# A change to a kernel

A Trainium2 kernel in Tile. Each change is traced through the code before it is run; then its result is given, and at the end why.

## The inputs

From the reference program:

~~~python
kernel_name = 'mk_xattn_ffn_d1_seqx_r4_6fd75a'
~~~

The reference program's inputs, by name, type and shape:

~~~text
x: float32 [1, 2048, 256]
ctx_1024: float32 [1, 1601, 256]
mask_BxS2_bk0: bool [1, 1601]
L0_xattn_ln_x_g: float32 [256]
L0_xattn_ln_x_b: float32 [256]
L0_xattn_ln_l_g: float32 [256]
L0_xattn_ln_l_b: float32 [256]
L0_xattn_q_gamma: float32 [64]
L0_xattn_k_gamma: float32 [64]
L0_xattn_W_q: float32 [256, 256]
L0_xattn_W_kv: float32 [256, 512]
L0_xattn_W_out: float32 [256, 256]
L0_xattn_b_out: float32 [256]
L0_ffn_w1: float32 [1024, 256]
L0_ffn_conv_w: float32 [1024, 1, 3]
L0_ffn_conv_b: float32 [1024]
L0_ffn_w2: float32 [256, 1024]
~~~

## The kernel

This version passes the check below.

~~~python
from contextlib import ExitStack
import concourse.bass as bass
import concourse.tile as tile
from concourse import mybir
from concourse.bass import ts
from concourse.masks import make_identity
from concourse._compat import with_exitstack
F32 = mybir.dt.float32
BF16 = mybir.dt.bfloat16
U8 = mybir.dt.uint8
AF = mybir.ActivationFunctionType
ALU = mybir.AluOpType
AX = mybir.AxisListType
PSUM = bass.MemoryType.PSUM
P = 128
FMAX = 3.4028234663852886e38
MAGIC = 12582912.0
LN_EPS = 1e-5
RMS_EPS = 1e-8
QUANT_EPS = 1e-5
@with_exitstack
def kernel_body(
    ctx: ExitStack,
    tc: tile.TileContext,
    x: bass.AP,
    latent_ctx: bass.AP,
    mask: bass.AP,
    ln_x_g: bass.AP,
    ln_x_b: bass.AP,
    ln_l_g: bass.AP,
    ln_l_b: bass.AP,
    q_gamma: bass.AP,
    k_gamma: bass.AP,
    w_q: bass.AP,
    w_kv: bass.AP,
    w_out: bass.AP,
    b_out: bass.AP,
    w1: bass.AP,
    conv_w: bass.AP,
    conv_b: bass.AP,
    w2: bass.AP,
    out: bass.AP,
):
    nc = tc.nc
    _, NL, D = x.shape
    NX = latent_ctx.shape[1]
    DH = q_gamma.shape[0]
    H = D // DH
    NPAIR = H * DH // P
    ND = D // P
    HID = w1.shape[0]
    NH = HID // P
    NQB = NL // P
    G = 256
    QPG = G // P
    NG = NL // G
    QW = 512
    NU = NL // QW
    NSUB = QW // P
    assert QW == 512 and NSUB * D == NPAIR * QW
    assert D == 256 and NPAIR == 2 and NL % 512 == 0
    x_t = x.rearrange("o (n p) d -> p (o n) d", p=P)
    out_t = out.rearrange("o (n p) d -> p (o n) d", p=P)
    NCB = (NX + P - 1) // P
    NLB = NL // P
    NKB = NCB + NLB
    NK = NKB * P
    const = ctx.enter_context(tc.tile_pool(name="const", bufs=1))
    sm = ctx.enter_context(tc.tile_pool(name="sm", bufs=4))
    ident = const.tile([P, P], F32, name="ident")
    make_identity(nc, ident)
    ident16 = const.tile([P, P], BF16, name="ident16")
    nc.vector.tensor_copy(ident16, ident)
    ones = const.tile([P, P], F32, name="ones")
    nc.gpsimd.memset(ones, 1.0)
    ones16 = const.tile([P, P], BF16, name="ones16")
    nc.vector.memset(ones16, 1.0)
    neg_half = const.tile([P, 2 * H], F32, name="neg_half")
    nc.gpsimd.memset(neg_half, -0.5)
    def inverse_root(x, floor, op, rows, shape, gpsimd=nc.gpsimd):
        gpsimd.tensor_scalar(x, x, floor, None, op)
        e = neg_half[:rows, : shape[-1]] if len(shape) == 1 else neg_half[
            :rows, : shape[0] * shape[1]
        ].rearrange("p (a b) -> p a b", a=shape[0])
        gpsimd.tensor_tensor(x, x, e, ALU.pow)
    wo_sb = const.tile([P, ND, D], F32, name="wo_sb")
    bo_sb = const.tile([P, D], F32, name="bo_sb")
    w1T = const.tile([P, ND, HID], BF16, name="w1T")
    w2T = const.tile([P, NH, D], BF16, name="w2T")
    cw_sb = const.tile([P, NH, 3], F32, name="cw_sb")
    cb_sb = const.tile([P, NH], F32, name="cb_sb")
    w_mean = const.tile([P, 2], F32, name="w_mean")
    maskc = const.tile([P, NCB], F32, name="maskc")
    xq_all = const.tile([P, ND, NL + 2], BF16, name="xq_all")
    units1 = const.tile([P, NQB], F32, name="units1")
    for edge in (0, NL + 1):
        nc.gpsimd.memset(xq_all[:, :, edge : edge + 1], 0.0)
    q_un = [const.tile([P, NPAIR * QW], F32, name=f"q_un{g}") for g in range(NU)]
    qT = [t.rearrange("p (j q) -> p j q", j=NPAIR) for t in q_un]
    x1 = [q_un[qb // NSUB].rearrange("p (s d) -> p s d", d=D)[:, qb % NSUB, :] for qb in range(NQB)]
    NC = QW // 32
    sel = const.tile([P, NC], F32, name="sel")
    nc.vector.tensor_copy(sel, ident[:, 0:NC])
    for base in (32, 80, 112):
        nc.vector.tensor_tensor(sel, sel, ident[:, base : base + NC], ALU.add)
    second = const.tile([P, 1], F32, name="second")
    nc.vector.memset(second, 0.0)
    for base in (32, 96):
        nc.vector.memset(second[base : base + 32, :], -1.0)
    att = ExitStack()
    keys = att.enter_context(tc.tile_pool(name="keys", bufs=1))
    kT = keys.tile([P, NPAIR, NK], F32, name="kT")
    v_sb = keys.tile([P, NKB, D], F32, name="v_sb")
    if NX % P:
        nc.gpsimd.memset(kT[:, :, NX : NCB * P], 0.0)
        nc.gpsimd.memset(v_sb[:, NCB - 1, :], 0.0)
    ring = att.enter_context(tc.tile_pool(name="ring", bufs=NCB + 1))
    mxp = att.enter_context(tc.tile_pool(name="mxp", bufs=1))
    ps_1 = ctx.enter_context(tc.tile_pool(name="ps_1", bufs=1, space=PSUM))
    ps_b = att.enter_context(tc.tile_pool(name="ps_b", bufs=3, space=PSUM))
    ps_o = att.enter_context(tc.tile_pool(name="ps_o", bufs=1, space=PSUM))
    def big(name):
        return ps_b.tile([P, 2, 512], F32, tag="big", name=name)
    def bank(name, shape, dtype=F32):
        return ps_1.tile(shape, dtype, tag="bank", name=name)
    def halves(hh):
        return slice(hh * DH, (hh + 1) * DH)
    class InOrder:
        def __init__(self, engine):
            self.engine = engine
        def __getattr__(self, name):
            def call(*args, **kwargs):
                return tc.keep_in_program_order(getattr(self.engine, name)(*args, **kwargs))
            return call
    tensor, vector = InOrder(nc.tensor), InOrder(nc.vector)
    scalar, gpsimd = InOrder(nc.scalar), InOrder(nc.gpsimd)
    units = [(g, pr) for g in range(NU) for pr in range(NPAIR)]
    mxs, staged = {}, {}
    def raw_scores(u, j, st, start=True, tensor=tensor):
        g, pr = units[u]
        for hh in range(2):
            tensor.matmul(
                st[:, hh, :], kT[halves(hh), pr, ts(j, P)], qT[g][halves(hh), pr, :],
                start=start, stop=True,
            )
    def look_ahead(u, j):
        free = u == 0
        if u not in mxs:
            mxs[u] = mxp.tile([P, 2, NC, NKB], F32, tag="mxs", name="mxs")
        st = big("sa")
        raw_scores(u, j, st, tensor=nc.tensor if free else tensor)
        yield
        if j < NCB:
            sg = ring.tile([P, 2, QW], F32, tag="sg", name="sg")
            (nc.scalar if free else scalar).activation(
                sg, st, AF.Identity, bias=maskc[:, j : j + 1]
            )
            staged[u, j] = st = sg
        yield
        (nc.vector if free else vector).tensor_reduce(
            mxs[u][:, :, :, j], st.rearrange("p h (c i) -> p h c i", i=32), AX.X, ALU.max,
            apply_transpose=True,
        )
        yield
    with tc.tile_pool(name="pro", bufs=1, side="right") as pro, tc.tile_pool(
        name="pw", bufs=2, side="right"
    ) as pw:
        groups = [(True, a, 4, P) for a in range(0, NL, 512)]
        for a in range(0, NX, 512):
            n = min(512, NX - a)
            groups.append((False, a, n // P, P) if n >= P else (False, a, 1, n))
        order = [0] + list(range(NL // 512, len(groups))) + list(range(1, NL // 512))
        groups = [groups[i] for i in order]
        toks = {}
        def load(i):
            latent, t0, nb, rows = groups[i]
            t = pw.tile([P, 4, D], F32, tag="tok", name="tok", bufs=3)
            if latent:
                nc.sync.dma_start(t, x_t[:, t0 // P : t0 // P + 4, :])
            else:
                nc.sync.dma_start(
                    t[:rows, :nb, :],
                    latent_ctx[0, t0 : t0 + nb * rows, :].rearrange("(b p) d -> p b d", p=rows),
                )
            toks[i] = t
        load(0)
        load(1)
        def column(name, src):
            t = pro.tile([P, ND], F32, name=name)
            nc.scalar.dma_start(t, src.rearrange("(c p) -> p c", p=P))
            return t
        def head_column(name, src):
            t = pro.tile([P, 1], F32, name=name)
            for i in range(P // DH):
                nc.scalar.dma_start(t[i * DH : (i + 1) * DH, :], src.rearrange("(d o) -> d o", o=1))
            return t
        lg, lb = column("lg", ln_l_g), column("lb", ln_l_b)
        wkv_sb = pro.tile([P, ND, 2 * D], F32, name="wkv_sb")
        nc.scalar.dma_start(wkv_sb, w_kv.rearrange("(c p) o -> p c o", p=P))
        wq_sb = pro.tile([P, ND, D], F32, name="wq_sb")
        nc.scalar.dma_start(wq_sb, w_q.rearrange("(c p) o -> p c o", p=P))
        kg, qg = head_column("kg", k_gamma), head_column("qg", q_gamma)
        xg, xb = column("xg", ln_x_g), column("xb", ln_x_b)
        mask8c = pro.tile([P, NCB], U8, name="mask8c")
        nc.gpsimd.memset(mask8c, 0)
        full = NX // P
        nc.scalar.dma_start(mask8c[:, :full], mask[0, : full * P].rearrange("(j p) -> p j", p=P))
        if NX % P:
            nc.scalar.dma_start(
                mask8c[: NX % P, full : full + 1], mask[0, full * P :].rearrange("(p o) -> p o", o=1)
            )
        nc.sync.dma_start(wo_sb, w_out.rearrange("(c p) o -> p c o", p=P))
        nc.sync.dma_start(bo_sb, b_out.rearrange("(o d) -> o d", o=1).to_broadcast([P, D]))
        nc.sync.dma_start(cw_sb, conv_w.rearrange("(c p) o k -> p c (o k)", p=P))
        nc.sync.dma_start(cb_sb, conv_b.rearrange("(c p) -> p c", p=P))
        def normalize(i):
            latent, _, nb, rows = groups[i]
            t = toks[i]
            st = pw.tile([P, 4, 6], F32, tag="st", name="st")
            mv = pw.tile([P, 4, 2], F32, tag="mv", name="mv")
            rs = pw.tile([P, 4], F32, tag="rs", name="rs")
            for b in range(nb):
                nc.vector.bn_stats(st[:rows, b, :], t[:rows, b, :])
                nc.vector.bn_aggr(mv[:rows, b, :], st[:rows, b, :])
            r, v = rs[:rows, :nb], mv[:rows, :nb, 1]
            if latent:
                nc.vector.tensor_scalar(r, v, 1.0 + LN_EPS, None, ALU.mult)
                inverse_root(r, LN_EPS * LN_EPS, ALU.add, rows, (nb,))
            else:
                nc.vector.tensor_copy(r, v)
                inverse_root(r, LN_EPS, ALU.add, rows, (nb,))
            for b in range(nb):
                nc.vector.tensor_scalar(
                    t[:rows, b, :], t[:rows, b, :], mv[:rows, b, 0:1], rs[:rows, b : b + 1],
                    ALU.subtract, ALU.mult,
                )
        feats = {}
        def to_features(i):
            latent, _, nb, rows = groups[i]
            g, b_ = (lg, lb) if latent else (xg, xb)
            n = nb * rows
            t = toks.pop(i)
            feats[i] = pw.tile([P, ND, 512], F32, tag="feat", name="feat")
            tp = big("tp")
            for c in range(ND):
                for b in range(nb):
                    nc.tensor.transpose(
                        tp[:, c, b * rows : (b + 1) * rows], t[:rows, b, ts(c, P)],
                        ident[:rows, :rows],
                    )
                nc.scalar.activation(
                    feats[i][:, c, :n], tp[:, c, :n], AF.Identity,
                    bias=b_[:, c : c + 1], scale=g[:, c : c + 1],
                )
        later = []
        def head_norm(src, nb, rows, gamma, dst, then):
            raw = pw.tile([P, 2, D], F32, tag="raw", name="raw", bufs=4)
            sq = pw.tile([P, 2, D], F32, tag="sq", name="sq")
            ss = pw.tile([P, 2, H], F32, tag="ss", name="ss", bufs=4)
            nc.scalar.activation(sq[:rows, :nb, :], src, AF.Square, scale=DH ** -0.5)
            nc.scalar.copy(raw[:rows, :nb, :], src)
            nc.vector.tensor_reduce(
                ss[:rows, :nb, :], sq[:rows, :nb, :].rearrange("p b (h d) -> p b h d", d=DH),
                AX.X, ALU.add,
            )
            s = ss[:rows, :nb, :]
            inverse_root(s, RMS_EPS * RMS_EPS, ALU.max, rows, (nb, H))
            def finish():
                nn = pw.tile([P, 2, D], F32, tag="nn", name="nn")
                nc.vector.tensor_tensor(
                    nn[:rows, :nb, :].rearrange("p b (h d) -> p b h d", d=DH),
                    raw[:rows, :nb, :].rearrange("p b (h d) -> p b h d", d=DH),
                    s.unsqueeze(3).to_broadcast([rows, nb, H, DH]), ALU.mult,
                )
                tp = ps_o.tile([P, NPAIR, 2 * P], F32, tag="ot", name="tph")
                for b in range(nb):
                    for j in range(NPAIR):
                        nc.tensor.transpose(
                            tp[:, j, b * rows : (b + 1) * rows], nn[:rows, b, ts(j, P)],
                            ident[:rows, :rows],
                        )
                nc.scalar.activation(dst, tp[:, :, : nb * rows], AF.Copy, scale=gamma)
                then()
            later.append(finish)
        ready = []
        def project_kv(j, nb, rows, feat, c0):
            kv = big("kv")
            for b in range(nb):
                for c in range(ND):
                    nc.tensor.matmul(
                        kv[:rows, b, :], feat[:, c, c0 + b * rows : c0 + (b + 1) * rows],
                        wkv_sb[:, c, :], start=(c == 0), stop=(c == ND - 1),
                    )
            nc.scalar.copy(v_sb[:rows, j : j + nb, :], kv[:rows, :nb, D:])
            head_norm(
                kv[:rows, :nb, :D], nb, rows, kg, kT[:, :, j * P : j * P + nb * rows],
                lambda: ready.extend(range(j, j + nb)),
            )
        def project_q(qb, feat, c0):
            qp = bank("qp", [P, 2, D])
            for b in range(2):
                for c in range(ND):
                    nc.tensor.matmul(
                        qp[:, b, :], feat[:, c, c0 + b * P : c0 + (b + 1) * P], wq_sb[:, c, :],
                        start=(c == 0), stop=(c == ND - 1),
                    )
            g, s = divmod(qb, NSUB)
            head_norm(qp, 2, P, qg, qT[g][:, :, s * P : (s + 2) * P], lambda: None)
        def parts(i):
            latent, t0, nb, rows = groups[i]
            feat = feats.pop(i)
            if latent:
                for b in range(0, nb, 2):
                    yield lambda b=b: project_q(t0 // P + b, feat, b * P)
            for b in range(0, nb, 2):
                n = min(2, nb - b)
                j = t0 // P + b + (NCB if latent else 0)
                yield lambda j=j, n=n, b=b: project_kv(j, n, rows, feat, b * P)
        normalize(0)
        nc.vector.tensor_scalar(qg, qg, DH ** -0.5, None, ALU.mult)
        to_features(0)
        normalize(1)
        nc.vector.tensor_scalar(maskc, mask8c, FMAX, -FMAX, ALU.mult, ALU.add)
        for i in range(len(groups)):
            if i + 2 < len(groups):
                load(i + 2)
            for n, part in enumerate(parts(i)):
                part()
                if n == 0 and i + 1 < len(groups):
                    to_features(i + 1)
                    if i + 2 < len(groups):
                        normalize(i + 2)
                if len(later) > 2:
                    later.pop(0)()
                for _ in range(min(2, len(ready))):
                    list(look_ahead(0, ready.pop(0)))
        while later or ready:
            if later:
                later.pop(0)()
            if ready:
                list(look_ahead(0, ready.pop(0)))
    plan = {}
    def at(k, call, first=False):
        calls = plan.setdefault(k, [])
        calls.insert(0 if first else len(calls), call)
    def quant_scales(amax, n, vector=nc.vector):
        vector.tensor_scalar(amax, amax, QUANT_EPS, None, ALU.max)
        sc = sm.tile([P, QPG], F32, tag="qsc", name="qsc")
        vector.reciprocal(sc[:, :n], amax)
        vector.tensor_scalar(sc[:, :n], sc[:, :n], 127.0, None, ALU.mult)
        return sc
    def product_units(amax, i):
        vector.tensor_scalar(amax, amax, w_mean[:, i : i + 1], 1.0 / 127.0, ALU.mult, ALU.mult)
    def as_rows(cols, n):
        cm = sm.tile([P, QPG, P], F32, tag="cm", name="cm", bufs=2)
        for i in range(n):
            gpsimd.tensor_scalar(cm[:, i, :], ones, cols[:, i : i + 1], None, ALU.mult)
        return cm
    def repeat_rows(tp, cm):
        for i in range(QPG):
            tensor.transpose(tp[:, i, :], cm[:, i, :], ident)
    wk = ctx.enter_context(tc.tile_pool(name="wk", bufs=1, side="right"))
    ptp = ctx.enter_context(tc.tile_pool(name="ptp", bufs=5, side="right"))
    acp = ctx.enter_context(tc.tile_pool(name="acp", bufs=2, side="right"))
    with att:
        shifts = {}
        def column_maxima(u):
            m1 = sm.tile([P, 2 * NC], F32, tag="m1", name="m1", bufs=2)
            vector.tensor_reduce(
                m1, mxs.pop(u).rearrange("p h c j -> p (h c) j"), AX.X, ALU.max
            )
            m4 = sm.tile([P, 4, 2 * NC], F32, tag="m4", name="m4", bufs=2)
            vector.tensor_copy(m4, m1.unsqueeze(1).to_broadcast([P, 4, 2 * NC]))
            return m4
        def transpose_maxima(m4):
            tp = big("tpm")[:, 0, :P]
            tensor.transpose(tp, m4.rearrange("p a b -> p (a b)"), ident)
            return tp
        def row_maxima(tp):
            nm = sm.tile([P, 32], F32, tag="nm", name="nm", bufs=2)
            vector.tensor_reduce(
                nm, tp.rearrange("p (a i) -> p i a", a=4), AX.X, ALU.max, negate=True
            )
            hi = sm.tile([P, 32], BF16, tag="hi", name="hi", bufs=2)
            scalar.copy(hi, nm)
            return nm, hi
        def place_maxima(nm, hi):
            val = sm.tile([P, 32], F32, tag="val", name="val", bufs=2)
            vector.scalar_tensor_tensor(val, hi, second, nm, ALU.mult, ALU.add)
            rows = wk.tile([P, NC, 32], BF16, tag="rows", name="rows", bufs=2)
            vector.tensor_tensor(
                rows, val.unsqueeze(1).to_broadcast([P, NC, 32]),
                sel.unsqueeze(2).to_broadcast([P, NC, 32]), ALU.mult,
            )
            return rows.rearrange("p c i -> p (c i)")
        def shift(st, rows, stop):
            for hh in range(2):
                tensor.matmul(
                    st[:, hh, :], ones16[halves(hh), :], rows[halves(hh), :], start=True, stop=stop
                )
        def spread_shift(u, rows):
            st = big("sh")
            shift(st, rows, True)
            nb = wk.tile([P, 2, QW], F32, tag="nb", name="nb")
            scalar.copy(nb, st)
            shifts[u] = (rows, nb)
        def subtract(u, j):
            gpsimd.tensor_tensor(staged[u, j], staged[u, j], shifts[u][1], ALU.add)
        def again(u, j):
            st = big("st")
            shift(st, shifts[u][0], False)
            raw_scores(u, j, st, start=False)
            staged[u, j] = st
        def exponential(u, j):
            pt = ptp.tile([P, 2, QW], F32, tag="pt", name="pt")
            scalar.activation(pt, staged.pop((u, j)), AF.Exp)
            return pt
        def attend(u, j, pt, ot, first, last):
            g, pr = units[u]
            for hh in range(2):
                h = 2 * pr + hh
                tensor.matmul(
                    ot[halves(hh), :], v_sb[:, j, h * DH : (h + 1) * DH], pt[:, hh, :],
                    start=first, stop=last,
                )
        def by_vector(u, b, n):
            if b == NB - 1:
                return n == 1
            return n == 1 and (b % 3 == 1 or (u == len(units) - 1 and b > 0))
        def add_up(u, b, n, pt, sums):
            acc = sums[n % 2]
            if by_vector(u, b, n):
                vector.tensor_tensor(acc, acc, pt, ALU.add)
            elif b == NB - 1:
                gpsimd.tensor_tensor(acc, acc, pt, ALU.add)
            elif b == 0:
                gpsimd.dma_start(acc, pt)
            else:
                gpsimd.dma_start(acc, pt, accum_op=ALU.add)
        def finish_unit(k, ot, sums, dst):
            vector.tensor_copy(dst, ot)
            box = {}
            acc, acd = sums
            def join():
                gpsimd.tensor_tensor(acc, acc, acd, ALU.add)
            def denominators():
                box["dn"] = bank("dn", [P, QW])
                for hh in range(2):
                    tensor.matmul(
                        box["dn"][halves(hh), :], ones[:, :DH], acc[:, hh, :],
                        start=True, stop=True,
                    )
            def divide():
                vector.reciprocal(box["dn"], box["dn"])
                vector.tensor_tensor(dst, dst, box["dn"], ALU.mult)
            for n, call in ((0, join), (1, denominators), (2, divide)):
                at(k + n, call)
        def finish_block(k, qb, oT, sub):
            box = {}
            def project_out():
                box["po"] = bank("po", [P, D])
                for c in range(ND):
                    tensor.matmul(
                        box["po"], oT[:, c, ts(sub, P)], wo_sb[:, c, :],
                        start=(c == 0), stop=(c == ND - 1),
                    )
            def residual():
                vector.tensor_tensor(x1[qb], box["po"], x1[qb], ALU.add)
                st = sm.tile([P, 6], F32, tag="st3", name="st3")
                box["mv"] = sm.tile([P, 2], F32, tag="mv3", name="mv3")
                vector.bn_stats(st, x1[qb])
                vector.bn_aggr(box["mv"], st)
            def inverse_deviation():
                inverse_root(box["mv"][:, 1:2], LN_EPS, ALU.add, P, (1,), gpsimd)
            def normalize():
                box["y"] = wk.tile([P, D], F32, tag="y", name="y")
                vector.tensor_scalar(
                    box["y"], x1[qb], box["mv"][:, 0:1], box["mv"][:, 1:2], ALU.subtract, ALU.mult
                )
                vector.tensor_reduce(
                    units1[:, qb : qb + 1], box["y"], AX.X, ALU.max, apply_absolute_value=True
                )
                box["sc"] = quant_scales(units1[:, qb : qb + 1], 1, vector)
            def quantize():
                vector.tensor_scalar(box["y"], box["y"], box["sc"][:, 0:1], None, ALU.mult)
                box["yq"] = wk.tile([P, D], BF16, tag="yq", name="yq", bufs=2)
                vector.tensor_scalar(box["yq"], box["y"], MAGIC, -MAGIC, ALU.add, ALU.add)
            def transpose():
                box["tp"] = bank("tpq", [P, ND, P], BF16)
                for c in range(ND):
                    tensor.transpose(box["tp"][:, c, :], box["yq"][:, ts(c, P)], ident16)
            def spread():
                t0 = 1 + qb * P
                scalar.copy(xq_all[:, :, t0 : t0 + P], box["tp"])
            def bias():
                gpsimd.tensor_tensor(x1[qb], x1[qb], bo_sb, ALU.add)
            for n, call in (
                (-1, bias), (0, project_out), (1, residual), (1, inverse_deviation), (2, normalize),
                (3, quantize), (3, transpose), (4, spread),
            ):
                at(k + n, call, call in (residual, spread))
        def quantize_weight(src, i):
            w_sb, box = [], {}
            def load():
                for k in range(2):
                    t = ring.tile([P, 2 * QW], F32, tag="sg", name="w_sb")
                    nc.sync.dma_start(t.rearrange("p (a d) -> p a d", d=src.shape[2]), src[:, k])
                    w_sb.append(t)
            def sums():
                box["part"] = sm.tile([P, 2], F32, tag="part", name="part")
                for k in range(2):
                    vector.tensor_reduce(
                        box["part"][:, k : k + 1], w_sb[k], AX.X, ALU.add,
                        apply_absolute_value=True,
                    )
            def total():
                box["tot"] = bank("tot", [P, 1])
                for k in range(2):
                    tensor.matmul(
                        box["tot"], ones, box["part"][:, k : k + 1], start=(k == 0), stop=(k == 1)
                    )
            def mean():
                wm = w_mean[:, i : i + 1]
                vector.tensor_scalar(
                    wm, box["tot"], 1.0 / (D * HID), QUANT_EPS, ALU.mult, ALU.max
                )
                box["wr"] = sm.tile([P, 1], F32, tag="wr", name="wr")
                vector.reciprocal(box["wr"], wm)
                box["wi"] = ring.tile([P, 4 * QW], BF16, tag="sg", name="wi")
            def part(k):
                f = w_sb[k]
                vector.tensor_scalar(f, f, box["wr"], MAGIC, ALU.mult, ALU.add)
                vector.tensor_scalar(f, f, MAGIC + 1.0, MAGIC - 1.0, ALU.min, ALU.max)
                vector.tensor_scalar(box["wi"][:, ts(k, 2 * QW)], f, -MAGIC, None, ALU.add)
            return box, load, [sums, total, mean, lambda: part(0), lambda: part(1)]
        def transpose_w1(box, c):
            wi = box["wi"].rearrange("p (a d) -> p a d", a=NH)
            tp = bank("tw1", [P, HID], BF16)
            for a in range(NH):
                tensor.transpose(tp[:, ts(a, P)], wi[:, a, ts(c, P)], ident16)
            scalar.copy(w1T[:, c, :], tp)
        def transpose_w2(box, hf):
            wi = box["wi"].rearrange("p (a d) -> p a d", a=ND)
            tp = bank("tw2", [P, NH // 2, D], BF16)
            for i in range(NH // 2):
                for a in range(ND):
                    tensor.transpose(
                        tp[:, i, ts(a, P)], wi[:, a, ts(hf * (NH // 2) + i, P)], ident16
                    )
            scalar.copy(w2T[:, ts(hf, NH // 2), :], tp)
        def weight_tasks(k):
            box1, load1, rest1 = quantize_weight(w1.rearrange("(k a p) d -> p k a d", p=P, k=2), 0)
            box2, load2, rest2 = quantize_weight(w2.rearrange("(k a p) d -> p k a d", p=P, k=2), 1)
            calls = [load1, load2, *rest1[:2], *rest2[:1], rest1[2], rest2[1], *rest1[3:], *rest2[2:]]
            calls += [lambda c=c: transpose_w1(box1, c) for c in range(ND)]
            calls += [lambda c=c: transpose_w2(box2, c) for c in range(2)]
            for n, call in enumerate(calls):
                at(k + n // 2, call)
        assert NKB == 29 and NCB == 13
        beats = [[NCB + i, i] for i in range(NCB)] + [list(range(2 * NCB, NKB))]
        NB = len(beats)
        AHEAD = NCB - 2
        early = [[0, 1, 2]] + [[i + 2] for i in range(1, AHEAD)]
        latents = iter(range(NCB, NKB))
        for i in range(1, AHEAD):
            early[i] += [next(latents) for _ in range(1 if i in (2, 5, 7, 10) else 2)]
        assert next(latents, None) is None
        pts = {}
        def unit_beat(k):
            u, b = divmod(k, NB)
            return (u, b, beats[b]) if u < len(units) else (u, b, [])
        def subtract_all(k):
            u, _, blocks = unit_beat(k)
            for j in blocks:
                if j < NCB:
                    subtract(u, j)
        spread_shift(0, place_maxima(*row_maxima(transpose_maxima(column_maxima(0)))))
        subtract_all(0)
        subtract_all(1)
        for j in beats[0]:
            if j >= NCB:
                again(0, j)
            pts[0, j] = exponential(0, j)
        oT = mx = ot = sums = None
        for k in range(len(units) * NB):
            u, b, blocks = unit_beat(k)
            v, _, following = unit_beat(k + 1)
            g, pr = units[u]
            ahead = u + 1 < len(units)
            if b == 0:
                if pr == 0:
                    oT = wk.tile([P, NPAIR, QW], F32, tag="oT", name="oT")
                ot = ps_o.tile([P, QW], F32, tag="ot", name="ot")
                sums = [acp.tile([P, 2, QW], F32, tag=t, name=t) for t in ("acc", "acd")]
                if not ahead:
                    weight_tasks(k + 4)
            pieces = plan.pop(k, [])
            for n, j in enumerate(blocks):
                if not by_vector(u, b, n):
                    add_up(u, b, n, pts[u, j], sums)
            if ahead and b == AHEAD:
                mx = column_maxima(u + 1)
            for j in following:
                if j < NCB:
                    pts[v, j] = exponential(v, j)
            looks = [look_ahead(u + 1, j) for j in early[b]] if ahead and b < AHEAD else []
            for n in range(max(1, len(looks))):
                for part in looks[n : n + 1]:
                    list(part)
                if n == 0:
                    for j in following:
                        if j >= NCB:
                            again(v, j)
                            pts[v, j] = exponential(v, j)
            if ahead and b == AHEAD + 1:
                spread_shift(u + 1, mx)
            for call in pieces:
                call()
            for n, j in enumerate(blocks):
                attend(u, j, pts[u, j], ot, (b, n) == (0, 0), (b, n) == (NB - 1, len(blocks) - 1))
            for n, j in enumerate(blocks):
                if by_vector(u, b, n):
                    add_up(u, b, n, pts[u, j], sums)
                del pts[u, j]
            if ahead and b == AHEAD:
                mx = place_maxima(*row_maxima(transpose_maxima(mx)))
            subtract_all(k + 2)
            if b == NB - 1:
                finish_unit(k + 1, ot, sums, oT[:, pr, :])
                if pr == NPAIR - 1:
                    nc.sync.dma_start(
                        q_un[g].rearrange("p (s d) -> p s d", d=D), x_t[:, ts(g, NSUB), :]
                    )
                    for sub in range(NSUB):
                        finish_block(k + 5 + 2 * sub, g * NSUB + sub, oT, sub)
    fp = ctx.enter_context(tc.tile_pool(name="fp", bufs=2))
    ps_h = ctx.enter_context(tc.tile_pool(name="ps_h", bufs=2, space=PSUM))
    ps_f = ctx.enter_context(tc.tile_pool(name="ps_f", bufs=2, space=PSUM))
    ps_y = ctx.enter_context(tc.tile_pool(name="ps_y", bufs=1, space=PSUM))
    ib_all = fp.tile([P, NL + 2], F32, name="ib_all", bufs=1)
    for edge in (0, NL + 1):
        nc.gpsimd.memset(ib_all[:, edge : edge + 1], 0.0)
    NP = NH // 2
    groups_ = [{} for _ in range(NG)]
    chunk = {}
    def small(name):
        return ps_f.tile([P, QPG, P], F32, tag="small", name=name)
    def unit_rows(g):
        cols = units1[:, g * QPG : (g + 1) * QPG]
        product_units(cols, 0)
        groups_[g]["cm"] = as_rows(cols, QPG)
    def unit_spread(g):
        tb = small("tpu")
        repeat_rows(tb, groups_[g].pop("cm"))
        scalar.copy(ib_all[:, 1 + g * G : 1 + (g + 1) * G], tb.rearrange("p i t -> p (i t)"))
    def hidden(s):
        g, c = s // NP, s % NP * 2
        ph = ps_h.tile([P, 2, 512], F32, tag="ph", name="ph")
        for j in range(2):
            for k in range(ND):
                tensor.matmul(
                    ph[:, j, : G + 2], w1T[:, k, ts(c + j, P)],
                    xq_all[:, k, g * G : g * G + G + 2], start=(k == 0), stop=(k == ND - 1),
                )
        chunk[s] = {"ph": ph}
    def dequantize(s):
        t0 = s // NP * G
        h = fp.tile([P, 2, G + 2], F32, tag="h", name="h", bufs=3)
        vector.tensor_tensor(
            h, chunk[s].pop("ph")[:, :, : G + 2],
            ib_all[:, t0 : t0 + G + 2].unsqueeze(1).to_broadcast([P, 2, G + 2]), ALU.mult,
        )
        chunk[s]["h"] = h
    def taps(s):
        g, c = s // NP, s % NP * 2
        if c == 0:
            groups_[g]["t"] = fp.tile([P, NH, G], F32, tag="t", name="t", bufs=3)
        t, h = groups_[g]["t"], chunk[s]["h"]
        side = fp.tile([P, 2, G], F32, tag="side", name="side", bufs=3)
        for j in range(2):
            scalar.activation(
                t[:, c + j, :], h[:, j, 1 : G + 1], AF.Identity,
                bias=cb_sb[:, c + j : c + j + 1], scale=cw_sb[:, c + j, 1:2],
            )
            scalar.activation(side[:, j, :], h[:, j, 0:G], AF.Copy, scale=cw_sb[:, c + j, 0:1])
        chunk[s]["side"] = side
    def last_tap(s):
        g, c = s // NP, s % NP * 2
        t, h, side = groups_[g]["t"], chunk[s]["h"], chunk[s]["side"]
        for j in range(2):
            vector.scalar_tensor_tensor(
                t[:, c + j, :], h[:, j, 2 : G + 2], cw_sb[:, c + j, 2:3], t[:, c + j, :],
                ALU.mult, ALU.add,
            )
        gpsimd.tensor_tensor(side, side, t[:, c : c + 2, :], ALU.add)
    def silu(s):
        g, c = s // NP, s % NP * 2
        scalar.activation(groups_[g]["t"][:, c : c + 2, :], chunk.pop(s)["side"], AF.Silu)
    def magnitudes(g):
        b = groups_[g]
        b["m"] = fp.tile([P, G], F32, tag="m", name="m")
        vector.tensor_reduce(
            b["m"], b["t"].rearrange("p c t -> p t c"), AX.X, ALU.max, apply_absolute_value=True
        )
    def columns(g):
        b = groups_[g]
        b["tp"] = small("tpa")
        for i in range(QPG):
            tensor.transpose(b["tp"][:, i, :], b["m"][:, ts(i, P)], ident)
    def scales(g):
        b = groups_[g]
        b["unit"] = sm.tile([P, QPG], F32, tag="am2", name="am2")
        vector.tensor_reduce(b["unit"], b.pop("tp"), AX.X, ALU.max)
        sc = quant_scales(b["unit"], QPG, vector)
        b["cm"] = as_rows(sc, QPG)
        product_units(b["unit"], 1)
    def scales_spread(g):
        b = groups_[g]
        b["tb"] = small("tpb")
        repeat_rows(b["tb"], b.pop("cm"))
    def rounding(g, c):
        b = groups_[g]
        half = b["t"][:, ts(c, NH // 2), :]
        vector.tensor_tensor(
            half, half,
            b["tb"].rearrange("p i t -> p (i t)").unsqueeze(1).to_broadcast([P, NH // 2, G]),
            ALU.mult,
        )
        if c == 0:
            b["hq"] = fp.tile([P, NH, G], BF16, tag="hq", name="hq")
        vector.tensor_scalar(
            b["hq"][:, ts(c, NH // 2), :], half, MAGIC, -MAGIC, ALU.add, ALU.add
        )
    def product(g):
        b = groups_[g]
        b["py"] = ps_y.tile([P, QPG, D], F32, tag="py", name="py")
        for i in range(QPG):
            for c in range(NH):
                tensor.matmul(
                    b["py"][:, i, :], b["hq"][:, c, ts(i, P)], w2T[:, c, :],
                    start=(c == 0), stop=(c == NH - 1),
                )
    def residual_out(g):
        b = groups_[g]
        for i in range(QPG):
            qb = g * QPG + i
            res = fp.tile([P, D], F32, tag="res", name="res", bufs=3)
            vector.scalar_tensor_tensor(
                res, b["py"][:, i, :], b["unit"][:, i : i + 1], x1[qb], ALU.mult, ALU.add
            )
            nc.sync.dma_start(out_t[:, qb, :], res)
    later_pieces = {
        6: (magnitudes,), 7: (columns, scales),
        8: (scales_spread, lambda g: rounding(g, 0)), 9: (lambda g: rounding(g, 1),),
        10: (product,), 11: (residual_out,),
    }
    last = NG * NP
    def slot(s):
        if s == 0:
            unit_spread(0)
            unit_spread(1)
            hidden(0)
        if 0 <= s - 2 < last:
            silu(s - 2)
        if s < last:
            dequantize(s)
            taps(s)
        if s % NP == 3 and s // NP + 2 < NG:
            unit_rows(s // NP + 2)
        if 0 <= s - 1 < last:
            last_tap(s - 1)
        for g in range(NG):
            for call in later_pieces.get(s - g * NP, ()):
                call(g)
            if g > 1 and s == (g - 2) * NP + 3:
                unit_spread(g)
        if s + 1 < last:
            hidden(s + 1)
    unit_rows(0)
    unit_rows(1)
    for s in range(last + NP + 4):
        for call in plan.pop(len(units) * NB + s, []):
            call()
        slot(s)
    assert not plan
_INS = [
    'x', 'ctx_1024', 'mask_BxS2_bk0',
    'L0_xattn_ln_x_g', 'L0_xattn_ln_x_b', 'L0_xattn_ln_l_g', 'L0_xattn_ln_l_b',
    'L0_xattn_q_gamma', 'L0_xattn_k_gamma', 'L0_xattn_W_q', 'L0_xattn_W_kv', 'L0_xattn_W_out',
    'L0_xattn_b_out', 'L0_ffn_w1', 'L0_ffn_conv_w', 'L0_ffn_conv_b', 'L0_ffn_w2',
]
_OUTS = [((1, 2048, 256), 'float32')]
def kernel(**inputs):
    import numpy as _np
    import concourse.bacc as _bacc
    import concourse.tile as _tile
    from concourse import mybir as _mybir
    from concourse.bass_utils import run_bass_kernel_spmd as _run
    nc = _bacc.Bacc("TRN2", target_bir_lowering=False, num_devices=1)
    arrays, args = {}, []
    for name in _INS:
        a = _np.ascontiguousarray(inputs[name])
        arrays[f"in_{name}_dram"] = a
        args.append(nc.dram_tensor(f"in_{name}_dram", a.shape, _mybir.dt.from_np(a.dtype), kind="ExternalInput").ap())
    for i, (shape, dtype) in enumerate(_OUTS):
        dt = _mybir.dt.from_np(_np.dtype(dtype))
        args.append(nc.dram_tensor(f"out_{i}_dram", shape, dt, kind="ExternalOutput").ap())
    with _tile.TileContext(nc) as tc:
        kernel_body(tc, *args)
    r = _run(nc, [arrays], core_ids=[0])
    got = tuple(r.results[0][f"out_{i}_dram"] for i in range(len(_OUTS)))
    return got[0]
~~~

## The check

Each version is built for the chip and then run in the instruction-level simulator with its race detector on. The run must end, and the outputs must be finite and agree with the reference within bounds. A version can fail by a data race, a semaphore race, a deadlock, NaN or inf, wrong values, a read of memory that it has not written, or a refusal by the build. The simulator fills memory that was never written with NaN and refuses most reads of bytes that still belong to an earlier tile. Tile gives a tile its slot at its first write; tiles of one tag take their slots in the order in which the code first writes them, while other ready work may be reordered; a deadlock over slots is found when the kernel is built.

## Change 1, to the kernel above

~~~diff
--- before.py
+++ after.py
@@ -340,9 +340,9 @@
             if ready:
                 list(look_ahead(0, ready.pop(0)))
     plan = {}
-    def at(k, call, first=False):
-        calls = plan.setdefault(k, [])
-        calls.insert(0 if first else len(calls), call)
+    MID, END = 0, 1
+    def at(k, call, when):
+        plan.setdefault((k, when), []).append(call)
     def quant_scales(amax, n, vector=nc.vector):
         vector.tensor_scalar(amax, amax, QUANT_EPS, None, ALU.max)
         sc = sm.tile([P, QPG], F32, tag="qsc", name="qsc")
@@ -373,19 +373,20 @@
             vector.tensor_copy(m4, m1.unsqueeze(1).to_broadcast([P, 4, 2 * NC]))
             return m4
         def transpose_maxima(m4):
-            tp = big("tpm")[:, 0, :P]
-            tensor.transpose(tp, m4.rearrange("p a b -> p (a b)"), ident)
+            tp = big("tpm")
+            tensor.transpose(tp[:, 0, :P], m4.rearrange("p a b -> p (a b)"), ident)
             return tp
         def row_maxima(tp):
             nm = sm.tile([P, 32], F32, tag="nm", name="nm", bufs=2)
-            vector.tensor_reduce(
-                nm, tp.rearrange("p (a i) -> p i a", a=4), AX.X, ALU.max, negate=True
-            )
             hi = sm.tile([P, 32], BF16, tag="hi", name="hi", bufs=2)
-            scalar.copy(hi, nm)
-            return nm, hi
-        def place_maxima(nm, hi):
-            val = sm.tile([P, 32], F32, tag="val", name="val", bufs=2)
+            for dst in (hi, nm):
+                vector.tensor_reduce(
+                    dst, tp[:, 0, :P].rearrange("p (a i) -> p i a", a=4), AX.X, ALU.max,
+                    negate=True,
+                )
+            return tp, nm, hi
+        def place_maxima(tp, nm, hi):
+            val = tp[:, 1, :32]
             vector.scalar_tensor_tensor(val, hi, second, nm, ALU.mult, ALU.add)
             rows = wk.tile([P, NC, 32], BF16, tag="rows", name="rows", bufs=2)
             vector.tensor_tensor(
@@ -404,8 +405,8 @@
             nb = wk.tile([P, 2, QW], F32, tag="nb", name="nb")
             scalar.copy(nb, st)
             shifts[u] = (rows, nb)
-        def subtract(u, j):
-            gpsimd.tensor_tensor(staged[u, j], staged[u, j], shifts[u][1], ALU.add)
+        def subtract(u, j, eng):
+            eng.tensor_tensor(staged[u, j], staged[u, j], shifts[u][1], ALU.add)
         def again(u, j):
             st = big("st")
             shift(st, shifts[u][0], False)
@@ -423,26 +424,31 @@
                     ot[halves(hh), :], v_sb[:, j, h * DH : (h + 1) * DH], pt[:, hh, :],
                     start=first, stop=last,
                 )
-        def by_vector(u, b, n):
-            if b == NB - 1:
-                return n == 1
-            return n == 1 and (b % 3 == 1 or (u == len(units) - 1 and b > 0))
-        def add_up(u, b, n, pt, sums):
-            acc = sums[n % 2]
-            if by_vector(u, b, n):
-                vector.tensor_tensor(acc, acc, pt, ALU.add)
+        def add_up(u, b, n, pt, sums, by_vector):
+            acc, acd, acv = sums
+            if by_vector != (n == 1 and (b % 3 == 0 or b == NB - 1 or u == len(units) - 1)):
+                return
+            if by_vector:
+                if b == 0:
+                    vector.tensor_copy(acv, pt)
+                else:
+                    vector.tensor_tensor(acv, acv, pt, ALU.add)
             elif b == NB - 1:
                 gpsimd.tensor_tensor(acc, acc, pt, ALU.add)
-            elif b == 0:
-                gpsimd.dma_start(acc, pt)
             else:
-                gpsimd.dma_start(acc, pt, accum_op=ALU.add)
-        def finish_unit(k, ot, sums, dst):
+                dst = acd if n else acc
+                if b == n:
+                    gpsimd.dma_start(dst, pt)
+                else:
+                    gpsimd.dma_start(dst, pt, accum_op=ALU.add)
+        def finish_unit(k, ot, sums, dst, only_two):
             vector.tensor_copy(dst, ot)
             box = {}
-            acc, acd = sums
+            acc, acd, acv = sums
             def join():
-                gpsimd.tensor_tensor(acc, acc, acd, ALU.add)
+                vector.tensor_tensor(acc, acc, acv, ALU.add)
+                if not only_two:
+                    vector.tensor_tensor(acc, acc, acd, ALU.add)
             def denominators():
                 box["dn"] = bank("dn", [P, QW])
                 for hh in range(2):
@@ -453,8 +459,9 @@
             def divide():
                 vector.reciprocal(box["dn"], box["dn"])
                 vector.tensor_tensor(dst, dst, box["dn"], ALU.mult)
-            for n, call in ((0, join), (1, denominators), (2, divide)):
-                at(k + n, call)
+            at(k, join, END)
+            at(k + 1, denominators, MID)
+            at(k + 1, divide, END)
         def finish_block(k, qb, oT, sub):
             box = {}
             def project_out():
@@ -495,10 +502,10 @@
             def bias():
                 gpsimd.tensor_tensor(x1[qb], x1[qb], bo_sb, ALU.add)
             for n, call in (
-                (-1, bias), (0, project_out), (1, residual), (1, inverse_deviation), (2, normalize),
-                (3, quantize), (3, transpose), (4, spread),
+                (-1, bias), (0, project_out), (0, residual), (1, inverse_deviation), (2, normalize),
+                (2, quantize), (3, transpose), (3, spread),
             ):
-                at(k + n, call, call in (residual, spread))
+                at(k + n, call, MID if call in (project_out, transpose) else END)
         def quantize_weight(src, i):
             w_sb, box = [], {}
             def load():
@@ -555,7 +562,7 @@
             calls += [lambda c=c: transpose_w1(box1, c) for c in range(ND)]
             calls += [lambda c=c: transpose_w2(box2, c) for c in range(2)]
             for n, call in enumerate(calls):
-                at(k + n // 2, call)
+                at(k + n // 2, call, END)
         assert NKB == 29 and NCB == 13
         beats = [[NCB + i, i] for i in range(NCB)] + [list(range(2 * NCB, NKB))]
         NB = len(beats)
@@ -569,14 +576,14 @@
         def unit_beat(k):
             u, b = divmod(k, NB)
             return (u, b, beats[b]) if u < len(units) else (u, b, [])
-        def subtract_all(k):
+        def subtract_all(k, eng):
             u, _, blocks = unit_beat(k)
             for j in blocks:
                 if j < NCB:
-                    subtract(u, j)
+                    subtract(u, j, eng)
         spread_shift(0, place_maxima(*row_maxima(transpose_maxima(column_maxima(0)))))
-        subtract_all(0)
-        subtract_all(1)
+        subtract_all(0, vector)
+        subtract_all(1, vector)
         for j in beats[0]:
             if j >= NCB:
                 again(0, j)
@@ -591,18 +598,18 @@
                 if pr == 0:
                     oT = wk.tile([P, NPAIR, QW], F32, tag="oT", name="oT")
                 ot = ps_o.tile([P, QW], F32, tag="ot", name="ot")
-                sums = [acp.tile([P, 2, QW], F32, tag=t, name=t) for t in ("acc", "acd")]
+                sums = [
+                    acp.tile([P, 2, QW], F32, tag=t, name=t, bufs=n)
+                    for t, n in (("acc", 2), ("acd", 1), ("acv", 1))
+                ]
                 if not ahead:
                     weight_tasks(k + 4)
-            pieces = plan.pop(k, [])
+            if b < NB - 2:
+                subtract_all(k + 2, gpsimd)
             for n, j in enumerate(blocks):
-                if not by_vector(u, b, n):
-                    add_up(u, b, n, pts[u, j], sums)
+                add_up(u, b, n, pts[u, j], sums, False)
             if ahead and b == AHEAD:
                 mx = column_maxima(u + 1)
-            for j in following:
-                if j < NCB:
-                    pts[v, j] = exponential(v, j)
             looks = [look_ahead(u + 1, j) for j in early[b]] if ahead and b < AHEAD else []
             for n in range(max(1, len(looks))):
                 for part in looks[n : n + 1]:
@@ -612,21 +619,26 @@
                         if j >= NCB:
                             again(v, j)
                             pts[v, j] = exponential(v, j)
+            for j in following:
+                if j < NCB:
+                    pts[v, j] = exponential(v, j)
             if ahead and b == AHEAD + 1:
                 spread_shift(u + 1, mx)
-            for call in pieces:
+            for call in plan.pop((k, MID), []):
                 call()
             for n, j in enumerate(blocks):
                 attend(u, j, pts[u, j], ot, (b, n) == (0, 0), (b, n) == (NB - 1, len(blocks) - 1))
+            for call in plan.pop((k, END), []):
+                call()
             for n, j in enumerate(blocks):
-                if by_vector(u, b, n):
-                    add_up(u, b, n, pts[u, j], sums)
+                add_up(u, b, n, pts[u, j], sums, True)
                 del pts[u, j]
             if ahead and b == AHEAD:
                 mx = place_maxima(*row_maxima(transpose_maxima(mx)))
-            subtract_all(k + 2)
+            if b >= NB - 2:
+                subtract_all(k + 2, vector)
             if b == NB - 1:
-                finish_unit(k + 1, ot, sums, oT[:, pr, :])
+                finish_unit(k + 1, ot, sums, oT[:, pr, :], not ahead)
                 if pr == NPAIR - 1:
                     nc.sync.dma_start(
                         q_un[g].rearrange("p (s d) -> p s d", d=D), x_t[:, ts(g, NSUB), :]
@@ -672,36 +684,36 @@
         )
         chunk[s]["h"] = h
     def taps(s):
-        g, c = s // NP, s % NP * 2
-        if c == 0:
-            groups_[g]["t"] = fp.tile([P, NH, G], F32, tag="t", name="t", bufs=3)
-        t, h = groups_[g]["t"], chunk[s]["h"]
-        side = fp.tile([P, 2, G], F32, tag="side", name="side", bufs=3)
+        c = s % NP * 2
+        h = chunk[s]["h"]
+        pre = fp.tile([P, 2, G], F32, tag="pre", name="pre", bufs=3)
+        side = fp.tile([P, 3, G], F32, tag="side", name="side", bufs=2)
         for j in range(2):
             scalar.activation(
-                t[:, c + j, :], h[:, j, 1 : G + 1], AF.Identity,
+                pre[:, j, :], h[:, j, 1 : G + 1], AF.Identity,
                 bias=cb_sb[:, c + j : c + j + 1], scale=cw_sb[:, c + j, 1:2],
             )
             scalar.activation(side[:, j, :], h[:, j, 0:G], AF.Copy, scale=cw_sb[:, c + j, 0:1])
-        chunk[s]["side"] = side
+        scalar.activation(side[:, 2, :], h[:, 1, 2 : G + 2], AF.Copy, scale=cw_sb[:, c + 1, 2:3])
+        chunk[s].update(pre=pre, side=side)
     def last_tap(s):
-        g, c = s // NP, s % NP * 2
-        t, h, side = groups_[g]["t"], chunk[s]["h"], chunk[s]["side"]
-        for j in range(2):
-            vector.scalar_tensor_tensor(
-                t[:, c + j, :], h[:, j, 2 : G + 2], cw_sb[:, c + j, 2:3], t[:, c + j, :],
-                ALU.mult, ALU.add,
-            )
-        gpsimd.tensor_tensor(side, side, t[:, c : c + 2, :], ALU.add)
+        c = s % NP * 2
+        h, pre, side = chunk[s]["h"], chunk[s]["pre"], chunk[s]["side"]
+        gpsimd.tensor_tensor(side[:, 1, :], side[:, 1, :], side[:, 2, :], ALU.add)
+        vector.scalar_tensor_tensor(
+            pre[:, 0, :], h[:, 0, 2 : G + 2], cw_sb[:, c, 2:3], pre[:, 0, :], ALU.mult, ALU.add
+        )
+        gpsimd.tensor_tensor(pre, pre, side[:, 0:2, :], ALU.add)
     def silu(s):
         g, c = s // NP, s % NP * 2
-        scalar.activation(groups_[g]["t"][:, c : c + 2, :], chunk.pop(s)["side"], AF.Silu)
+        if c == 0:
+            groups_[g]["t"] = fp.tile([P, G, NH], F32, tag="t", name="t", bufs=3)
+        t = groups_[g]["t"][:, :, c : c + 2]
+        scalar.activation(t.rearrange("p t c -> p c t"), chunk.pop(s)["pre"], AF.Silu)
     def magnitudes(g):
         b = groups_[g]
         b["m"] = fp.tile([P, G], F32, tag="m", name="m")
-        vector.tensor_reduce(
-            b["m"], b["t"].rearrange("p c t -> p t c"), AX.X, ALU.max, apply_absolute_value=True
-        )
+        vector.tensor_reduce(b["m"], b["t"], AX.X, ALU.max, apply_absolute_value=True)
     def columns(g):
         b = groups_[g]
         b["tp"] = small("tpa")
@@ -718,26 +730,22 @@
         b = groups_[g]
         b["tb"] = small("tpb")
         repeat_rows(b["tb"], b.pop("cm"))
-    def rounding(g, c):
+    def rounding(g, i):
         b = groups_[g]
-        half = b["t"][:, ts(c, NH // 2), :]
+        part = b["t"][:, ts(i, P), :]
         vector.tensor_tensor(
-            half, half,
-            b["tb"].rearrange("p i t -> p (i t)").unsqueeze(1).to_broadcast([P, NH // 2, G]),
-            ALU.mult,
+            part, part, b["tb"][:, i, :].unsqueeze(2).to_broadcast([P, P, NH]), ALU.mult
         )
-        if c == 0:
-            b["hq"] = fp.tile([P, NH, G], BF16, tag="hq", name="hq")
-        vector.tensor_scalar(
-            b["hq"][:, ts(c, NH // 2), :], half, MAGIC, -MAGIC, ALU.add, ALU.add
-        )
+        if i == 0:
+            b["hq"] = fp.tile([P, G, NH], BF16, tag="hq", name="hq")
+        vector.tensor_scalar(b["hq"][:, ts(i, P), :], part, MAGIC, -MAGIC, ALU.add, ALU.add)
     def product(g):
         b = groups_[g]
         b["py"] = ps_y.tile([P, QPG, D], F32, tag="py", name="py")
         for i in range(QPG):
             for c in range(NH):
                 tensor.matmul(
-                    b["py"][:, i, :], b["hq"][:, c, ts(i, P)], w2T[:, c, :],
+                    b["py"][:, i, :], b["hq"][:, ts(i, P), c], w2T[:, c, :],
                     start=(c == 0), stop=(c == NH - 1),
                 )
     def residual_out(g):
@@ -779,9 +787,11 @@
     unit_rows(0)
     unit_rows(1)
     for s in range(last + NP + 4):
-        for call in plan.pop(len(units) * NB + s, []):
+        for call in plan.pop((len(units) * NB + s, MID), []):
             call()
         slot(s)
+        for call in plan.pop((len(units) * NB + s, END), []):
+            call()
     assert not plan
 _INS = [
     'x', 'ctx_1024', 'mask_BxS2_bk0',
~~~

### Trace

1. Hunks in the diff's order.
 - `at` now takes MID or END, and the plan is keyed by `(k, when)`.
 - `transpose_maxima`, `row_maxima`, `place_maxima`: the "big" PSUM tile `tp` stays in use. `hi` is reduced directly on VectorE, and `val` is `tp[:, 1, :32]`.
 - `subtract` takes an engine.
 - `add_up`, `finish_unit`: three accumulators `acc`, `acd`, `acv` with 2, 1 and 1 slots.
 - `finish_block`: new beats; `weight_tasks`: the same beats, now at END.
 - Main loop: `subtract_all` moves to the top for `b < NB - 2`. The `exponential` calls for `j < NCB` move from before the look-ahead loop to after it. Planned calls split in two.
 - FFN: `pre`, `side` [P, 3, G], `t` and `hq` stored as [P, G, NH]; `rounding` works per 128 tokens; `product` reads `hq` with a step. The tail pops MID, then runs `slot`, then pops END.

2. Row maxima. `tensor_reduce` reads one PSUM operand and writes `hi` (BF16, SBUF), then `nm` (F32). It is a maximum, not a sum. `val` is a 4-byte PSUM write by VectorE, which the Trainium skill's PSUM page allows. Its inputs `hi`, `second`, `nm` are all in SBUF. The product `rows` then has one PSUM input, `val`, and one SBUF input, `sel`; the limit of one PSUM tensor input is kept. Bytes `tp[:, 1, :32]` are written by `scalar_tensor_tensor` just before they are read. Values: where `second` is 0 the row is `nm` rounded to BF16, elsewhere it is `nm - hi`, as before. Closed.

3. Subtract placement. NB is 14. For b = 0..11, beat b+2 lies in the same unit, so `shifts[u]` exists. For b = 12 and 13 the call is at the end, after `spread_shift(u + 1, mx)` at b = AHEAD + 1 = 12. The tile subtracted at beat k is exponentiated at beat k+1, so `staged` still holds it. Values are in order.

4. The moved `exponential`: does the ring still have slots? The line is `ring = ...tile_pool(name="ring", bufs=NCB + 1)`, with NCB = 13 by the assert, so tag "sg" has 14 slots. Before the loop, unit 0 has staged 13 tiles, j = 0..12. The pre-loop runs `pts[0, j] = exponential(0, j)` for beats[0] = [13, 0], which ends the life of sg(0,0). Live at the start of k = 0: sg(0,1)..sg(0,12), twelve tiles. Free: two slots.

5. Beat k = 0 by hand. `early[0]` is `[0, 1, 2]`, and all three are below NCB, so each look-ahead runs `sg = ring.tile(...)` and its ScalarE `activation`.
 - Look 0 writes sg(1,0): one free slot remains.
 - In n == 0, `following` = beats[1] = [14, 1]. The inner loop takes only `j >= NCB`, so it runs `again(0, 14)` and `exponential(0, 14)`. That reads a PSUM "big" tile and frees no ring slot.
 - Look 1 writes sg(1,1): no free slot remains.
 - Look 2 must write sg(1,2). Every slot is held by sg(0,1)..sg(0,12), sg(1,0) and sg(1,1).
 The earliest release is sg(0,1), whose last reader is `exponential(0, 1)`. That call now sits in `for j in following: if j < NCB:` after the whole look-ahead loop.

6. Could something else release a slot? sg(1,0) and sg(1,1) are read only in unit 1. sg(0,2) onward are exponentiated at later beats. `subtract_all(2, gpsimd)` only rewrites sg(0,2) in place. The count of releases before look 2's write is therefore zero. In the earlier order `exponential(0, 1)` came first: eleven live and three free, exactly what three looks need. There was no spare slot to absorb the move.

7. Could the scheduler pull `exponential(0, 1)` ahead? It is issued as `scalar.activation`, and `scalar` is `InOrder(nc.scalar)`, which wraps each instruction in `tc.keep_in_program_order`. The staging write in `look_ahead(u + 1, j)` uses `nc.scalar` only when `free`, that is for u == 0. Here the argument is 1, so it also goes through the in-order `scalar`. Both sit on ScalarE in code order: the sg(1,2) write, then `exponential(0, 1)`. The write waits for the slot, and the slot waits for a later instruction of the same ordered stream. The body of `keep_in_program_order` is left out, so this rests on its name and use. With it the cycle is closed, and no semaphore value or timing alters it.

8. A middle trip, taken as if beat 0 had passed. After beat 0, live tiles are sg(0,2)..sg(0,12), eleven, plus three of unit 1: 14 of 14. At k = 1, `early[1]` starts with 3, so sg(1,3) needs a slot, while `exponential(0, 2)` comes after the loop. The same block recurs at every beat up to b = 10, where j = 12 is staged, for units 0 to 6. In the last unit `looks` is empty.

9. `pt` slots: five. At beat 12 two blocks are live and three follow; at beat 13 three are live and two follow. Five suffice.

10. Accumulators. Non-last unit: `acc` gets its plain write at b = 0, n = 0; `acd` at b = 1, n = 1; `acv` is copied at b = 0, n = 1. Beat 13 sends n = 0 and n = 2 to `acc` by GpSimd and n = 1 to `acv`. In the last unit every n = 1 goes to `acv`, and `only_two` skips the never-written `acd`. The sums agree, and the acp slots total four of 4 KiB, as before.

11. Plan timings. `join` at k END precedes `denominators` at k + 1 MID and `divide` at END. In `finish_block`, `project_out` MID precedes `residual` END of the same beat; `normalize` and `quantize` follow at END, then `transpose` MID and `spread` END. Each box entry exists before its use.

12. FFN. `side[:, 2, :]` holds the third tap for row 1 and is added before `pre` takes `side[:, 0:2, :]`; row 0's third tap goes in through VectorE. All three taps enter once per row. `hq[:, ts(i, P), c]` is a stationary operand with a step of NH elements along the free dimension, an ordinary element step. GpSimd touches only SBUF there. No fault found.

13. Weighing. Steps 5 to 7 give a cycle over ring slots at the first beat of the main loop, present on every schedule that keeps ScalarE in program order. The build finds such a cycle before any simulation. Nothing else found competes with it. The forecast is a deadlock over the "sg" slots, with sg(1,2) waiting for `exponential(0, 1)`.

Verdict before the run: it deadlocks (chance of passing: 4 in 100).

### Result

The version deadlocked.

~~~text
DeadlockException: Deadlock detected!
Tile sg_1103 (needed by I-1104, InstActivation from kernel.py::133) is waiting for a slot of tag 'sg' (without tag= or offset=, a tile's tag is its name) of pool 'ring' (bufs=14); all of that tag's slots are held by sg_1084, sg_1097, sg_456, sg_484, sg_490, sg_544, sg_550, sg_578, sg_584, sg_642, sg_648, sg_707, sg_713, sg_738.
Tile sa_1129 (needed by I-1130, InstMatmult from kernel.py::133) is waiting for a slot of tag 'big' of pool 'ps_b' (bufs=3); all of that tag's slots are held by sa_1100, sa_1116, st_1122.
If the tiles on a line above must be live at the same time, raise bufs= for their tag or give some of them another tag.
  line 818, in kernel: with _tile.TileContext(nc) as tc:
~~~

## Trying a fix

Step 5 found this. `sg_1103` is sg(1,2); `sg_1084` and `sg_1097` are sg(1,0) and sg(1,1), and the other twelve holders are sg(0,1) to sg(0,12). The stalled "big" tile `sa_1129` follows from it. Step 8 requires the release before every beat's first look-ahead.

~~~diff
--- before.py
+++ after.py
@@ -611,4 +611,7 @@
             if ahead and b == AHEAD:
                 mx = column_maxima(u + 1)
+            for j in following:
+                if j < NCB:
+                    pts[v, j] = exponential(v, j)
             looks = [look_ahead(u + 1, j) for j in early[b]] if ahead and b < AHEAD else []
             for n in range(max(1, len(looks))):
@@ -620,7 +623,4 @@
                             again(v, j)
                             pts[v, j] = exponential(v, j)
-            for j in following:
-                if j < NCB:
-                    pts[v, j] = exponential(v, j)
             if ahead and b == AHEAD + 1:
                 spread_shift(u + 1, mx)
~~~

At beat 0 the exponential leaves eleven live "sg" tiles and three free slots for three looks. Beats 1 to 10 each release one tile before staging one, so the count peaks at 14. The `pt` count still peaks at five, and subtractions still precede their exponentials. The remaining risk is a fault hidden behind the deadlock, such as the new strided layouts or the three accumulators; recounting their orders found none, so a pass is likely. Chance of passing: 88 in 100.

The patched version passed the check.

The pass confirms that releasing a slot before the looks ends the cycle; it was not run on a chip, and no hunk was tested alone. The patch cures the fault for the check, giving up the later place of the `j < NCB` exponentials. The cause's "before every beat's first look-ahead" is too wide: beat 0 has two free slots and needs the release only before its third look. The message prints no block indices, so the cause's sg(u,j) names are likely readings.

## Why change 1 failed

The rule stands in the text of the check: a tile takes its slot at its first write, and a deadlock over slots is found at the build. A write on an engine kept in program order must therefore not wait for a slot that only a later instruction of that engine releases. Before the change, the `j < NCB` exponentials stood ahead of the look loop, so each beat released a slot before it staged new tiles.

On a chip. The build stops while the instructions are being ordered, so no program exists and nothing reaches a chip.

The trace in hindsight. One sentence of step 6 is false: sg(1,0) and sg(1,1) are not read only in unit 1, since the `tensor_reduce` of `look_ahead` reads each of them during unit 0, and `exponential(1, 0)` runs at unit 0's last beat. Their last reads still come after beat 0, so step 6's count of zero releases stands. Step 5 decided it. Step 7 rested on the left-out body of `keep_in_program_order`; the deadlock agrees with its reading. Step 8's recurrence at later beats was never reached in a run, but its count shows that a release only after the first look would have come too late from beat 1 on with `early` as it stands. The trace did not mention the "big" line, which follows from the same block. Steps 9 to 12 closed their places by reading. The failing version stopped at the build and tested none of them; the patched version ran with those hunks in place and passed, so no second fault showed in the check.

To carry over. When a change moves the last reader of a pooled tile past new writes of the same tag on an engine kept in program order, count live and free slots at each write for the first beat and for a full later beat.
